# A change to a kernel

A Trainium2 kernel in raw Bass. Each change is traced through the code before it is run; then its result is given, and at the end why.

## The inputs

From the reference program:

~~~python
kernel_name = 'mk_adj_ffn_d1_adj_r2_70d53b'
~~~

The reference program's inputs, by name, type and shape:

~~~text
x: float32 [16, 512, 128]
adj: float32 [16, 512, 512]
L0_gnn_w_se: float32 [3, 128]
L0_gnn_b_se: float32 [3]
L0_gnn_conv1_w: float32 [128, 128, 1]
L0_gnn_bn1_g: float32 [128]
L0_gnn_bn1_b: float32 [128]
L0_gnn_bn1_m: float32 [128]
L0_gnn_bn1_v: float32 [128]
L0_gnn_conv2_w: float32 [128, 128, 17]
L0_gnn_bn2_g: float32 [128]
L0_gnn_bn2_b: float32 [128]
L0_gnn_bn2_m: float32 [128]
L0_gnn_bn2_v: float32 [128]
L0_gnn_w_msg: float32 [128, 128]
L0_gnn_b_msg: float32 [128]
L0_gnn_w_ih: float32 [384, 256]
L0_gnn_b_ih: float32 [384]
L0_gnn_w_hh: float32 [384, 128]
L0_gnn_b_hh: float32 [384]
L0_ffn_gamma: float32 [128]
L0_ffn_beta: float32 [128]
L0_ffn_Wr: float32 [128, 8]
L0_ffn_br: float32 [8]
L0_ffn_W1: float32 [8, 128, 256]
L0_ffn_b1: float32 [8, 256]
L0_ffn_W2: float32 [8, 256, 128]
L0_ffn_b2: float32 [8, 128]
~~~

## The kernel

This version passes the check below. Parts that the changes do not touch are left out, as marked.

~~~python
from contextlib import ExitStack
import numpy as np
import concourse.bass as bass
from concourse import mybir
F32 = mybir.dt.float32
F32R = mybir.dt.float32r
U32 = mybir.dt.uint32
I32 = mybir.dt.int32
ALU = mybir.AluOpType
ACT = mybir.ActivationFunctionType
AX = mybir.AxisListType
P = 128
GRAPHS = 16
NODES = 512
NT = NODES // P
TOKENS = GRAPHS * NODES
TAPS = 17
PAD = TAPS // 2
SPACE = 3
S_ROWS = [0, SPACE, 2 * SPACE, 3 * SPACE, 64, 64 + SPACE, 96, 96 + SPACE]
EXPERTS = 8
HALVES = 2
TOP = 2
EPS = 1e-5
TILE = 256
TT = TILE // P
SLOTS = 4
RING = 2 * SLOTS
DENSE = 2
ROUTED = GRAPHS - DENSE
TILES = ROUTED * NODES * TOP // TILE + EXPERTS - 1
LAST = TILES - (SLOTS * (ROUTED - 1) - (EXPERTS - 1))
STREAMED = SLOTS * (ROUTED - 1)
SPACED = 2
TAKEN = SLOTS * TILE
REGION = TOKENS + 4 * P
ROW = 144
R_W = P
R_ID = P + EXPERTS
DUMMY = EXPERTS * REGION
SE, CONV1, MSG = 0, 1, 2
CONV_A = 3
TAPS_A = (TAPS + 1) // 2
CONV_B = CONV_A + TAPS_A
TAPS_B = TAPS // 2
IH = CONV_B + TAPS_B
HH = IH + 6
CONV_S = HH + 3
SPLIT_BLOCKS = CONV_S + TAPS_B
W1 = HH + 3
W2 = W1 + 16
BLOCKS = W2 + 16
WCOLS = BLOCKS * P
HALF = NODES // 2
PADDED = NODES + 2 * PAD
(V_G1, V_G2, V_V1, V_V2, V_B1, V_B2, V_M1, V_M2, V_IH, V_HH, V_GAMMA, V_BETA, V_SE, V_EB1, V_BR, V_BM,
 V_WR, V_EB2) = (0, 1, 2, 3, 4, 5, 6, 7, 8, 11, 14, 15, 16, 17, 33, 33 + EXPERTS, 34 + EXPERTS, 34 + 2 * EXPERTS)
VCOLS = V_EB2 + EXPERTS
D_SC1, D_SC2, D_BI1, D_BI2, D_R, D_Z, D_P1, D_P2, D_N = range(9)
C_ID = 0
C_TRI = C_ID + P
C_DU = C_TRI + P
C_DV = C_DU + 1
C_IOTA = C_DV + 1
C_HALF = C_IOTA + EXPERTS + 1
C_BASE = C_HALF + 2 * NT
C_START = C_BASE + EXPERTS
C_TID = C_START + EXPERTS
C_STEP = C_TID + NT
C_TRI8 = C_STEP + LAST
C_OH = C_TRI8 + EXPERTS * EXPERTS
CCOLS = C_OH + EXPERTS * EXPERTS
W1COLS = 4 * P
X_B1 = 2 * P
X_B2 = X_B1 + HALVES
X_OH = X_B2 + 1
XCOLS = 272
ROUTER_GAP = 3
ROUTER_PRE = 12
ROUTER_STEPS = 20
DENSE_STEPS = 9
AT_SUM, AT_NORM, AT_ROUTE = 1, 6, 9
TAB_STEPS = 16
LAST_STEPS = 15
def constants():
    c = np.zeros((P, CCOLS), np.float32)
    c[:, C_ID:C_ID + P] = np.eye(P)
    c[:, C_TRI:C_TRI + P] = np.triu(np.ones((P, P)), 1)
    for i in range(SPACE):
        c[[2 * SPACE + i, 3 * SPACE + i], C_DU] = -1.0
        c[[SPACE + i, 3 * SPACE + i], C_DV] = -1.0
        c[2 * 32 + SPACE + i, C_DU] = -1.0
        c[3 * 32 + SPACE + i, C_DV] = -1.0
    c[:, C_IOTA:C_IOTA + EXPERTS] = np.arange(EXPERTS)
    c[:, C_IOTA + EXPERTS] = EXPERTS
    c[:, C_HALF:C_HALF + 2 * NT] = -0.5
    c[:, C_BASE:C_BASE + EXPERTS] = np.arange(EXPERTS) * REGION
    c[:, C_START:C_START + EXPERTS] = np.arange(EXPERTS) * REGION // P
    c[:, C_TID:C_TID + NT] = np.arange(P)[:, None] + P * np.arange(NT) - NODES
    c[:, C_STEP:C_STEP + LAST] = np.arange(LAST) * TILE
    c[:, C_TRI8:C_TRI8 + 64] = np.tril(np.ones((8, 8))).reshape(-1)
    c[:, C_OH:C_OH + 64] = np.eye(8).reshape(-1)
    return c
def pad_rows():
    r = np.zeros((SLOTS, TILE, ROW), np.float32)
    r[:, :, R_ID] = (TOKENS + np.arange(TILE)).astype(np.uint32).view(np.float32)
    return r.reshape(SLOTS * TILE, ROW)
def gnn_moe(nc, x, adj_t, weights, vectors, consts, pads, routed, w1_all, w2_all, out):
    x_v = x.rearrange("g (t p) d -> g p t d", p=P)
    adj_v = adj_t.rearrange("g (t p) n -> g p t n", p=P)
    out_v = out[0:TOKENS, :].rearrange("(g t p) d -> g p t d", p=P, t=NT)
    with ExitStack() as ctx:
        def sb(name, shape, dt=F32):
            return ctx.enter_context(nc.sbuf_tensor(name, shape, dt))
        def bank(name):
            return ctx.enter_context(nc.psum_tensor(name, [P, 512], F32))
        def sem(name):
            return ctx.enter_context(nc.semaphore(name))
        with ExitStack() as early:
            def once(name, shape, dt=F32):
                return early.enter_context(nc.sbuf_tensor(name, shape, dt))
            w_raw = once("w_raw", [P, (3 + TAPS + TAPS_B) * P])
            gates_raw = once("gates_raw", [P, 9 * P])
            w1_raw = once("w1_raw", [P, 16 * P])
            w1_s = once("w1_s", [P, EXPERTS, W1COLS], F32R)
            w2_s = once("w2_s", [P, EXPERTS, XCOLS])
            beta_b = once("beta_b", [P, P])
        xt = [sb(f"xt{i}", [P, TT, ROW]) for i in range(RING)]
        w1_t = [sb(f"w1_t{i}", [P, W1COLS], F32R) for i in range(RING)]
        w2_t = [sb(f"w2_t{i}", [P, XCOLS]) for i in range(RING)]
        yT = [sb(f"yT{i}", [P, TILE]) for i in range(2)]
        y_t = [sb(f"y_t{i}", [P, TT, P]) for i in range(RING)]
        xT_h = [sb(f"xT_h{i}", [P, TILE], F32R) for i in range(2)]
        xT_l = [sb(f"xT_l{i}", [P, TILE], F32R) for i in range(2)]
        ge = [sb(f"ge{i}", [P, HALVES, TILE]) for i in range(2)]
        pick_w = [sb(f"pick_w{i}", [P, TT, EXPERTS]) for i in range(4)]
        own_w = [sb(f"own_w{i}", [P, TT]) for i in range(4)]
        wd1 = [sb(f"wd1_{i}", [P, W1COLS], F32R) for i in range(2)]
        wd2 = [sb(f"wd2_{i}", [P, XCOLS]) for i in range(2)]
        xd_h = [sb(f"xd_h{i}", [P, NODES], F32R) for i in range(DENSE)]
        xd_l = [sb(f"xd_l{i}", [P, NODES], F32R) for i in range(DENSE)]
        late_end = sb("late_end", [P, 512])
        w_hi = sb("w_hi", [P, SPLIT_BLOCKS * P], F32R)
        w_lo = sb("w_lo", [P, SPLIT_BLOCKS * P], F32R)
        vec = sb("vec", [P, VCOLS])
        dv = sb("dv", [P, 10])
        cst = sb("cst", [P, CCOLS])
        tri_r = sb("tri_r", [P, P], F32R)
        ones_r = sb("ones_r", [P, P], F32R)
        wr_g = sb("wr_g", [P, EXPERTS])
        br_b = sb("br_b", [P, EXPERTS])
        x_ln = sb("x_ln", [P, NT, P])
        x_res = sb("x_res", [P, NT, P])
        adj = sb("adj", [P, NT, NODES])
        st = sb("st", [P, 2, NT, 6])
        mv = sb("mv", [P, 2, NT, 2])
        ve = sb("ve", [P, 2 * NT])
        spare = sb("spare", [P, 2])
        rs = sb("rs", [P, 2 * NT])
        nb = sb("nb", [P, NT])
        xl = sb("xl", [P, NT, P])
        xlT = sb("xlT", [P, NODES])
        xlT_h = sb("xlT_h", [P, NODES], F32R)
        xlT_l = sb("xlT_l", [P, NODES], F32R)
        h1 = sb("h1", [P, PADDED + 2])
        diff = sb("diff", [P, 2, PADDED // 2])
        cv_h = sb("cv_h", [P, 3, PADDED // 2], F32R)
        cv_l = sb("cv_l", [P, 3, PADDED // 2], F32R)
        u_s = sb("u_s", [P, NODES], F32R)
        v_s = sb("v_s", [P, NODES], F32R)
        msg_t = sb("msg_t", [P, NT, P])
        ex = sb("ex", [P, NT, NODES])
        s_f, msg_f = (ex[:, j, :] for j in range(1, 3))
        xc_h = sb("xc_h", [P, NODES], F32R)
        xc_l = sb("xc_l", [P, NODES], F32R)
        nm_h, nm_l = (tile[:, :, :].rearrange("p h m -> p (h m)")[:, 0:NODES] for tile in (cv_h, cv_l))
        tr = sb("tr", [P, NODES])
        tz = sb("tz", [P, NODES])
        both = tz[:, 0:HALF]
        gh = sb("gh", [P, NODES])
        gr = sb("gr", [P, NODES])
        nn = sb("nn", [P, NODES])
        xc = nn
        x1 = sb("x1", [P, NT, P])
        x1_d = [sb(f"x1_d{i}", [P, NT, P]) for i in range(DENSE - 1)] + [x1]
        w_d = [sb(f"w_d{i}", [P, NT, EXPERTS]) for i in range(DENSE)]
        row = sb("row", [P, NT, ROW])
        xnT = sb("xnT", [P, NODES])
        lg = sb("lg", [P, NT, EXPERTS])
        top = sb("top", [P, NT, 8])
        top_i = sb("top_i", [P, NT, 8], U32)
        pick = sb("pick", [P, NT, 2])
        gap = sb("gap", [P, NT])
        gap_t = sb("gap_t", [P, NT])
        w12 = sb("w12", [P, NT, 2])
        hot = sb("hot", [P, NT, 2, EXPERTS])
        hot_w = sb("hot_w", [P, NT, 2, EXPERTS])
        sel = sb("sel", [P, NT, EXPERTS], F32R)
        pre = sb("pre", [P, NT + 1, EXPERTS], F32R)
        tid = sb("tid", [P, NT])
        at_f = sb("at_f", [P, NT, 2])
        at_u = sb("at_u", [P, NT * 2], U32)
        t_c = sb("t_c", [1, EXPERTS], I32)
        t_q = sb("t_q", [1, EXPERTS], I32)
        t_a = sb("t_a", [1, EXPERTS])
        t_d = sb("t_d", [1, EXPERTS])
        t_tri = sb("t_tri", [1, EXPERTS, EXPERTS])
        t_cum = sb("t_cum", [1, EXPERTS])
        t_z = sb("t_z", [1, EXPERTS + 1])
        t_le = sb("t_le", [1, LAST, EXPERTS])
        t_e = sb("t_e", [1, LAST])
        t_oh = sb("t_oh", [1, LAST, EXPERTS + 1])
        t_s = sb("t_s", [1, LAST])
        t_mc = sb("t_mc", [1, EXPERTS + 1])
        t_tk = sb("t_tk", [1, EXPERTS])
        t_start = [sb(f"t_start{i}", [1, SLOTS], I32) for i in range(2)] + [sb("t_start_last", [1, LAST], I32)]
        t_expert = [sb(f"t_expert{i}", [1, SLOTS], I32) for i in range(2)] + [sb("t_expert_last", [1, LAST], I32)]
        t_pad = sb("t_pad", [1, EXPERTS], I32)
        parts = {
            "first": (SE, 3, w_raw[:, (TAPS + TAPS_B) * P:(TAPS + TAPS_B + 3) * P]),
            "conv_s": (CONV_S, TAPS_B, w_raw[:, TAPS * P:(TAPS + TAPS_B) * P]),
            "conv_a": (CONV_A, TAPS_A, w_raw[:, 0:TAPS_A * P]),
            "conv_b": (CONV_B, TAPS_B, w_raw[:, TAPS_A * P:TAPS * P]),
            "gates": (IH, 9, gates_raw[:]),
        }
        G0, G1, G2, H0, H1, Y, C2, M = (bank(n) for n in ("G0", "G1", "G2", "H0", "H1", "Y", "C2", "M"))
        DIST = (G2, G1, G0, M)
        LOGITS, RANKS, COUNTS = C2[:, 0:32], C2[:, 32:64], C2[:, 64:64 + EXPERTS]
        XT, HID, YO = (H1, G2), (H0, G0), (Y, G1)
        w_loaded, w_hi_done, w_lo_done = (
            {name: sem(f"{what}_{name}") for name in parts} for what in ("w_loaded", "w_hi", "w_lo"))
        vec_loaded, cst_loaded = sem("vec_loaded"), sem("cst_loaded")
        conv_summed = sem("conv_summed")
        zeroed, rows_set = sem("zeroed"), sem("rows_set")
        dv_step, dv_pow = sem("dv_step"), sem("dv_pow")
        w1_loaded, w2_loaded, w1_hi, w12_ready, w12_stored = map(
            sem, ("w1_loaded", "w2_loaded", "w1_hi", "w12_ready", "w12_stored"))
        beta_set, pe_br, br_set, pe_b1, b1_set = map(sem, ("beta_set", "pe_br", "br_set", "pe_b1", "b1_set"))
        pads_stored = sem("pads_stored")
        x_ln_loaded, x_res_loaded, adj_loaded, out_set, rows_out = map(
            sem, ("x_ln_loaded", "x_res_loaded", "adj_loaded", "out_set", "rows_out"))
        pe_xnT, pe_xT, pe_conv1, pe_s, pe_msg, pe_router, pe_dist, pe_rank, pe_conv2, pe_msgT = map(
            sem, ("pe_xnT", "pe_xT", "pe_conv1", "pe_s", "pe_msg", "pe_router", "pe_dist", "pe_rank",
                  "pe_conv2", "pe_msgT"))
        pe_conv_s = sem("pe_conv_s")
        pe_nmp, pe_r, pe_z, pe_hn, pe_n, pe_outT = map(sem, ("pe_nmp", "pe_r", "pe_z", "pe_hn", "pe_n", "pe_outT"))
        xnT_f32, xlT_f32, h1_f32, s_f32, msg_f32, msg_done, gap_tanh, uv_hi, exp_done = map(
            sem, ("xnT_f32", "xlT_f32", "h1_f32", "s_f32", "msg_f32", "msg_done", "gap_tanh", "uv_hi", "exp_done"))
        both_f32, xc_hi, nmp_hi, r_tanh, z_tanh, gh_f32, n_tanh = map(
            sem, ("both_f32", "xc_hi", "nmp_hi", "r_tanh", "z_tanh", "gh_f32", "n_tanh"))
        ln1_step, xl_ready, ln2_step, nb_done, xn_ready, x1_ready, rstd = map(
            sem, ("ln1_step", "xl_ready", "ln2_step", "nb_done", "xn_ready", "x1_ready", "rstd"))
        xlT_hi, xlT_split, odd_hi, odd_split = map(sem, ("xlT_hi", "xlT_split", "odd_hi", "odd_split"))
        rt_step, uv_split, a_prod, xc_pre, xc_split = map(
            sem, ("rt_step", "uv_split", "a_prod", "xc_pre", "xc_split"))
        diff_f32, diff_hi, diff_split = map(sem, ("diff_f32", "diff_hi", "diff_split"))
        nmp_split, gate_step, gru_step, xc_base = map(sem, ("nmp_split", "gate_step", "gru_step", "xc_base"))
        tab_step, xd_hi, xd_split = map(sem, ("tab_step", "xd_hi", "xd_split"))
        wd1_in = [sem(f"wd1_in{i}") for i in range(2)]
        wd2_in = [sem(f"wd2_in{i}") for i in range(2)]
        xt_in = [sem(f"xt_in{i}") for i in range(RING)]
        w1_in = [sem(f"w1_in{i}") for i in range(RING)]
        w2_in = [sem(f"w2_in{i}") for i in range(RING)]
        pe_xtT, xT_hi, xT_split, pe_h, gelu_done, pe_y, yT_done, pe_yT, own_step, own_done, y_done, added = map(
            sem, ("pe_xtT", "xT_hi", "xT_split", "pe_h", "gelu_done", "pe_y", "yT_done", "pe_yT", "own_step",
                  "own_done", "y_done", "added"))
        def hi(block, width=P):
            return w_hi[:, block * P:block * P + width]
        def lo(block, width=P):
            return w_lo[:, block * P:block * P + width]
        def is_graph(g, n):
            return isinstance(g, int) and g == n
        def flat(tile):
            return tile[:, :, :].rearrange("p t d -> p (t d)")
        def tile_of(at, j):
            g, pair, odd = at
            if j == SLOTS:
                return SLOTS * (g - 2), SLOTS * odd, 16 * pair
            return SLOTS * (g - 3) + j, SLOTS * (1 - odd) + j, 16 * (pair if odd else pair - 1)
        def x1_of(d):
            return x1 if d < ROUTED else x1_d[d - ROUTED]
        def router_first(d):
            return ROUTER_STEPS * min(d, ROUTED) + DENSE_STEPS * max(0, d - ROUTED)
        def last_items():
            dense = [(q, e, u) for q in range(DENSE) for e in range(EXPERTS) for u in range(NODES // TILE)]
            m, n, k = STREAMED, STREAMED, 0
            while n < STREAMED + LAST or k < len(dense):
                if n < STREAMED + LAST:
                    yield m, n, n % RING, 16 * (n // RING + 1)
                    m, n = m + 1, n + 1
                if n > STREAMED + SPACED or n == STREAMED + LAST:
                    for q, e, u in dense[k:k + 2]:
                        yield m, q, e, u, k // 2
                        m, k = m + 1, k + 1
        items = list(last_items())
        def bank_set(m):
            return 0 if m < STREAMED else m % 2
        def is_tile(item):
            return len(item) == 4
        def last_of_load(k):
            return max(item[0] for item in items if not is_tile(item) and item[4] == k)
        def run(iteration):
            for g in range(GRAPHS):
                iteration((g, g // 2, g % 2), tail=g > 0, more=g < GRAPHS - 1, moe=g > 2)
        block = ctx.enter_context(nc.Block())
        @block.sync
        def _(sp):
            def load(name):
                first, blocks, raw = parts[name]
                sp.dma_start(raw, weights[:, first * P:(first + blocks) * P]).then_inc(w_loaded[name], 16)
            sp.dma_start(x_ln[:], x_v[0]).then_inc(x_ln_loaded, 16)
            sp.dma_start(vec[:], vectors).then_inc(vec_loaded, 16)
            sp.dma_start(cst[:], consts).then_inc(cst_loaded, 16)
            for name in ("first", "conv_a", "conv_b"):
                load(name)
            sp.dma_start(adj[:], adj_v[0]).then_inc(adj_loaded, 16)
            load("gates")
            sp.dma_start(w1_raw[:], weights[:, W1 * P:(W1 + 16) * P]).then_inc(w1_loaded, 16)
            sp.dma_start(w2_s[:, :, 0:2 * P],
                         weights[:, W2 * P:(W2 + 16) * P].rearrange("p (e h) -> p e h", e=EXPERTS)).then_inc(w2_loaded, 16)
            sp.dma_start(routed[DUMMY:DUMMY + SLOTS * TILE, :], pads).then_inc(pads_stored, 16)
            sp.dma_start(out[TOKENS:TOKENS + TILE, :], pads[0:TILE, 0:P]).then_inc(out_set, 16)
            def tile_loads(j, at, e):
                sp.dma_start(xt[j][:], routed[bass.ds(at, TILE), :].rearrange("(t p) c -> p t c", p=P)).then_inc(
                    xt_in[j], 16)
                sp.dma_start(w1_t[j][:].bitcast(F32), w1_all[bass.ds(e, 1), :, :].rearrange("e p h -> p (e h)")).then_inc(
                    w1_in[j], 16)
                sp.dma_start(w2_t[j][:], w2_all[bass.ds(e, 1), :, :].rearrange("e p h -> p (e h)")).then_inc(w2_in[j], 16)
            def choice(table, i):
                at = sp.value_load(t_start[table][0:1, i:i + 1], min_val=0, max_val=DUMMY + (SLOTS - 1) * TILE)
                e = sp.value_load(t_expert[table][0:1, i:i + 1], min_val=0, max_val=EXPERTS - 1)
                return at, e
            def dense_loads(k):
                if k >= 2:
                    sp.wait_ge(pe_y, last_of_load(k - 2) + 1)
                    sp.wait_ge(yT_done, last_of_load(k - 2) + 1)
                e = k % EXPERTS
                sp.dma_start(wd1[k % 2][:].bitcast(F32), w1_all[e, :, :]).then_inc(wd1_in[k % 2], 16)
                sp.dma_start(wd2[k % 2][:], w2_all[e, :, :]).then_inc(wd2_in[k % 2], 16)
            def iteration(at, tail, more, moe):
                g, pair, odd = at
                d = g - 1
                def slot(j):
                    if g >= 4:
                        sp.wait_ge(added, 16 * TT * (SLOTS * (g - 4) + j + 1))
                    tile_loads(SLOTS * odd + j, *chosen[j])
                if g == 1:
                    sp.wait_ge(w12_ready, 2)
                    sp.dma_start(w1_all.rearrange("e p h -> p e h"), w1_s[:].bitcast(F32)).then_inc(w12_stored, 16)
                    sp.dma_start(w2_all.rearrange("e p h -> p e h"), w2_s[:]).then_inc(w12_stored, 16)
                if tail:
                    sp.wait_ge(x1_ready, d + 1)
                    if d < ROUTED:
                        sp.dma_start(out_v[d], x1[:]).then_inc(out_set, 16)
                if more:
                    sp.wait_ge(a_prod, NT * g + NT)
                    sp.dma_start(adj[:], adj_v[g + 1]).then_inc(adj_loaded, 16)
                if g < GRAPHS - 2:
                    sp.wait_ge(xl_ready, g + 2)
                    sp.dma_start(x_ln[:], x_v[g + 2]).then_inc(x_ln_loaded, 16)
                if 2 <= g <= ROUTED:
                    sp.wait_ge(tab_step, TAB_STEPS * (g - 1))
                sp.dma_start(x_res[:], x_v[g]).then_inc(x_res_loaded, 16)
                if g == 2:
                    sp.wait_ge(w12_stored, 32)
                    sp.wait_ge(pads_stored, 16)
                if 2 <= g <= ROUTED:
                    chosen = [choice(odd, j) for j in range(SLOTS)]
                    sp.wait_ge(rows_out, 16 * NT * TOP * (g - 1))
                    for j in range(SLOTS):
                        slot(j)
            sp.wait_ge(xl_ready, 1)
            sp.dma_start(x_ln[:], x_v[1]).then_inc(x_ln_loaded, 16)
            run(iteration)
            for k in range(2):
                dense_loads(k)
            sp.wait_ge(tab_step, TAB_STEPS * (ROUTED - 1) + LAST_STEPS)
            for e in range(EXPERTS):
                at = sp.value_load(t_pad[0:1, e:e + 1], min_val=e * REGION, max_val=e * REGION + TOKENS)
                sp.dma_start(routed[bass.ds(at, TILE), :], pads[0:TILE, :]).then_inc(pads_stored, 16)
            sp.wait_ge(rows_out, 16 * NT * TOP * ROUTED)
            sp.wait_ge(pads_stored, 16 * (EXPERTS + 1))
            def last_loads(n):
                at, e = choice(2, n - STREAMED)
                sp.wait_ge(added, 16 * TT * (n - RING + 1))
                tile_loads(n % RING, at, e)
            n, k = STREAMED, 2
            while n < STREAMED + LAST or k < DENSE * EXPERTS:
                if n < STREAMED + LAST:
                    last_loads(n)
                    n += 1
                if k < DENSE * EXPERTS and n >= STREAMED + 6:
                    dense_loads(k)
                    k += 1
            for q in range(DENSE):
                sp.wait_ge(y_done, last_of_load((q + 1) * EXPERTS - 1) + 1)
                sp.dma_start(out_v[ROUTED + q], x1_d[q][:]).then_inc(out_set, 16)
            sp.wait_ge(out_set, 16 * (GRAPHS + 1))
            sp.wait_ge(added, 16 * TT * (STREAMED + LAST))
        @block.tensor
        def _(pe):
            ident = cst[:, C_ID:C_ID + P]
            def product(psum, w, rhs_h, rhs_l, start=True, stop=True):
                pe.matmul(psum, hi(w), rhs_h, start=start, stop=False)
                pe.matmul(psum, hi(w), rhs_l, start=False, stop=False)
                return pe.matmul(psum, lo(w), rhs_h, start=False, stop=stop)
            def transposes(psum, tile):
                for t in range(NT):
                    last = pe.transpose(psum[:, t * P:(t + 1) * P], tile[:, t * P:(t + 1) * P], ident)
                return last
            def row_transposes(psum, tile, blocks):
                for t in range(blocks):
                    last = pe.transpose(psum[:, t * P:(t + 1) * P], tile[:, t, 0:P], ident)
                return last
            def conv_sum(a, b):
                for i in range(a, b):
                    w = CONV_S + i if i < TAPS_B else CONV_A + i
                    last = product(C2[:, 0:HALF], w, cv_h[:, 2, i:i + HALF], cv_l[:, 2, i:i + HALF],
                                   start=(i == 0), stop=(i == TAPS_A - 1))
                if b == TAPS_A:
                    last.then_inc(pe_conv_s, 1)
            def conv_diff(a, b):
                for k in range(a, b):
                    h, i = divmod(k, TAPS_A)
                    last = product(C2[:, h * HALF:(h + 1) * HALF], CONV_A + k, cv_h[:, h, i:i + HALF],
                                   cv_l[:, h, i:i + HALF], start=(i == 0), stop=(k in (TAPS_A - 1, TAPS - 1)))
                if b == TAPS:
                    last.then_inc(pe_conv2, 1)
            def dist(j):
                pe.matmul(DIST[j][:], u_s[:, j * P:(j + 1) * P], v_s[:], start=True, stop=True).then_inc(pe_dist, 1)
            def turn(n, j, loads, s=0, free=1):
                pe.wait_ge(xt_in[j], loads)
                if n > 0:
                    pe.wait_ge(xT_split, n + 1 - free)
                row_transposes(XT[s], xt[j], TT).then_inc(pe_xtT, 1)
            def hidden_products(psum, w, x_h, x_l):
                for h in range(HALVES):
                    half = psum[:, h * TILE:(h + 1) * TILE]
                    pe.matmul(half, w[:, h * P:(h + 1) * P], x_h, start=True, stop=False)
                    pe.matmul(half, w[:, h * P:(h + 1) * P], x_l, start=False, stop=False)
                    last = pe.matmul(half, w[:, (2 + h) * P:(3 + h) * P], x_h, start=False, stop=True)
                last.then_inc(pe_h, 1)
            def hidden(n, j, loads, m=None):
                m = n if m is None else m
                pe.wait_ge(xT_split, n + 1)
                pe.wait_ge(w1_in[j], loads)
                if m > 0:
                    pe.wait_ge(gelu_done, m if m <= STREAMED else m - 1)
                hidden_products(HID[bank_set(m)], w1_t[j], xT_h[n % 2][:], xT_l[n % 2][:])
            def dense_hidden(m, q, e, u, k):
                pe.wait_ge(xd_split, q + 1)
                pe.wait_ge(wd1_in[k % 2], 16 * (k // 2 + 1))
                pe.wait_ge(gelu_done, m - 1)
                cols = slice(u * TILE, (u + 1) * TILE)
                hidden_products(HID[bank_set(m)], wd1[k % 2], xd_h[q][:, cols], xd_l[q][:, cols])
            def second(m, w2):
                pe.wait_ge(gelu_done, m + 1)
                if m > 0:
                    pe.wait_ge(y_done, m if m <= STREAMED else m - 1)
                for h in range(HALVES):
                    last = pe.matmul(YO[bank_set(m)][:, 0:TILE], w2[:, h * P:(h + 1) * P], ge[m % 2][:, h, :],
                                     start=(h == 0), stop=(h == HALVES - 1))
                last.then_inc(pe_y, 1)
            def back(m):
                pe.wait_ge(yT_done, m + 1)
                for t in range(TT):
                    last = pe.transpose(YO[bank_set(m)][:, TILE + t * P:TILE + (t + 1) * P],
                                        yT[m % 2][:, t * P:(t + 1) * P], ident)
                last.then_inc(pe_yT, 1)
            def first(g):
                pe.wait_ge(xlT_split, g + 1)
                if not is_graph(g, 0):
                    pe.wait_ge(nmp_split, g)
                product(G0[:], CONV1, xlT_h[:], xlT_l[:]).then_inc(pe_conv1, 1)
            def head(g):
                if not is_graph(g, 0):
                    pe.wait_ge(r_tanh, g)
                product(G2[:], SE, xlT_h[:], xlT_l[:]).then_inc(pe_s, 1)
                if not is_graph(g, 0):
                    pe.wait_ge(z_tanh, g)
                product(G1[:], MSG, xlT_h[:], xlT_l[:]).then_inc(pe_msg, 1)
            def iteration(at, tail, more, moe):
                g, pair, odd = at
                d = g - 1
                def tile_a(j):
                    if moe:
                        hidden(*tile_of(at, j))
                    if (moe and (j < SLOTS - 1 or more)) or (g == 2 and j == SLOTS - 1):
                        turn(*tile_of(at, j + 1))
                    if moe and not is_graph(tile_of(at, j)[0], 0):
                        back(tile_of(at, j)[0] - 1)
                def tile_b(j):
                    if moe:
                        second(tile_of(at, j)[0], w2_t[tile_of(at, j)[1]])
# ... lines 495 to 599 left out
            g = GRAPHS - 1
            back(STREAMED - 1)
            pe.wait_ge(nmp_split, GRAPHS)
            pe.wait_ge(r_tanh, GRAPHS)
            pe.wait_ge(z_tanh, GRAPHS)
            for i in range(-2, len(items) + 1):
                if i + 2 < len(items) and is_tile(items[i + 2]):
                    m, n, j, loads = items[i + 2]
                    turn(n, j, loads, bank_set(m), 1 + (n > STREAMED))
                if 0 <= i + 1 < len(items):
                    if is_tile(items[i + 1]):
# ... lines 611 to 632 left out
        def _(act):
            def w_hi_part(name):
                first, blocks, raw = parts[name]
                if name == "conv_s":
                    act.wait_ge(conv_summed, 1)
                else:
                    act.wait_ge(w_loaded[name], 16)
                nc.scalar.copy(w_hi[:, first * P:(first + blocks) * P], raw).then_inc(w_hi_done[name], 1)
            def turned(n, s=0, before=None):
                act.wait_ge(pe_xtT, n + 1)
                if n >= 2:
                    act.wait_ge(pe_h, n - 1 if before is None else before + 1)
                nc.scalar.copy(xT_h[n % 2][:], XT[s][:, 0:TILE]).then_inc(xT_hi, 1)
            def gelu(m, w2):
                act.wait_ge(pe_h, m + 1)
                if m >= 2:
                    act.wait_ge(pe_y, m - 1)
                for h in range(HALVES):
                    last = nc.scalar.activation(ge[m % 2][:, h, :], HID[bank_set(m)][:, h * TILE:(h + 1) * TILE], ACT.Gelu,
                                                bias=w2[:, X_B1 + h:X_B1 + h + 1])
                last.then_inc(gelu_done, 1)
            def results(m, w2):
                act.wait_ge(pe_y, m + 1)
                if m >= 2:
                    act.wait_ge(pe_yT, m - 1)
                nc.scalar.activation(yT[m % 2][:], YO[bank_set(m)][:, 0:TILE], ACT.Identity,
                                     bias=w2[:, X_B2:X_B2 + 1]).then_inc(yT_done, 1)
            def normalized_rows(d):
                act.wait_ge(nb_done, d + 1)
                if d > 0:
                    act.wait_ge(rows_out, 16 * NT * TOP * min(d, ROUTED))
                else:
                    act.wait_ge(zeroed, 2)
                for t in range(NT):
                    last = nc.scalar.activation(row[:, t, 0:P], x1_of(d)[:, t, :], ACT.Identity, scale=rs[:, t:t + 1],
                                                bias=nb[:, t:t + 1])
                last.then_inc(xn_ready, 1)
            def gap_weights(d):
                act.wait_ge(rt_step, router_first(d) + ROUTER_GAP)
                nc.scalar.activation(gap_t[:], gap[:], ACT.Tanh, scale=0.5).then_inc(gap_tanh, 1)
            def turned_hi(graph):
                act.wait_ge(pe_xT, graph + 1)
                nc.scalar.copy(xlT_h[:], M[:]).then_inc(xlT_hi, 1)
            def first(g):
                act.wait_ge(pe_conv1, g + 1)
                if not is_graph(g, 0):
                    act.wait_ge(diff_split, g)
                nc.scalar.activation(h1[:, PAD:PAD + NODES], G0[:], ACT.Relu, scale=dv[:, D_SC1:D_SC1 + 1],
                                     bias=dv[:, D_BI1:D_BI1 + 1]).then_inc(h1_f32, 1)
            def iteration(at, tail, more, moe):
                g, pair, odd = at
                d = g - 1
                def tile_turned(j):
                    if (moe and (j < SLOTS or more)) or (g == 2 and j == SLOTS):
                        turned(tile_of(at, j)[0])
                def tile_gelu(j):
                    if moe:
                        n, slot, loads = tile_of(at, j)
                        act.wait_ge(w2_in[slot], loads)
                        gelu(n, w2_t[slot])
                def tile_results(j):
                    n = tile_of(at, 0)[0] + j
                    if moe and n >= 0:
                        results(n, w2_t[n % RING])
# ... lines 697 to 770 left out
            d = GRAPHS - 1
            results(STREAMED - 1, w2_t[(STREAMED - 1) % RING])
            number = {item[1]: item[0] for item in items if is_tile(item)}
            for i in range(-2, len(items)):
# ... lines 775 to 790 left out
                if i == AT_NORM:
                    act.wait_ge(pe_xnT, d + 1)
                    act.wait_ge(xd_split, DENSE - 1)
                    nc.scalar.copy(xnT[:], C2[:]).then_inc(xnT_f32, 1)
                if i == AT_ROUTE + 1:
                    gap_weights(d)
        @block.gpsimd
        def _(pool):
            def w_lo_part(name):
                first, blocks, raw = parts[name]
                cols = slice(first * P, (first + blocks) * P)
                pool.wait_ge(w_hi_done[name], 1)
                nc.gpsimd.tensor_tensor(w_lo[:, cols], raw, w_hi[:, cols].bitcast(F32),
                                        ALU.subtract).then_inc(w_lo_done[name], 1)
            def add(n, m=None):
                j = n % RING
                pool.wait_ge(y_done, (n if m is None else m) + 1)
                if n > 0:
                    pool.wait_ge(added, 16 * TT * n)
                for t in range(TT):
                    nc.gpsimd.indirect_dma_start(
                        out=out, out_offset=bass.IndirectOffsetOnAxis(
                            ap=xt[j][:, t, R_ID:R_ID + 1].bitcast(U32), axis=0),
                        in_=y_t[j][:, t, :], in_offset=None, compute_op=ALU.add).then_inc(added, 16)
            def powers(a, b):
                nc.gpsimd.tensor_tensor(rs[:, a:b], ve[:, a:b], cst[:, C_HALF:C_HALF + b - a], ALU.pow).then_inc(rstd, 1)
# ... lines 817 to 819 left out
                def tile_add(j):
                    n = tile_of(at, 0)[0] + j
                    if moe and n >= 0:
                        add(n)
# ... lines 824 to 865 left out
            run(iteration)
            add(STREAMED - 1)
            pool.wait_ge(out_set, 16 * (ROUTED + 1))
            for item in items:
                if is_tile(item):
                    add(item[1], item[0])
                if item[0] == STREAMED:
                    pool.wait_ge(ln2_step, 3 * GRAPHS)
                    powers(0, NT)
        @block.vector
        def _(dve):
            def w_lo_part(name):
                first, blocks, raw = parts[name]
                cols = slice(first * P, (first + blocks) * P)
                dve.wait_ge(w_hi_done[name], 1)
                nc.vector.tensor_tensor(w_lo[:, cols], raw, w_hi[:, cols].bitcast(F32),
                                        ALU.subtract).then_inc(w_lo_done[name], 1)
            def split(src, dst_h, dst_l, hi_done, lo_done, g):
                nc.vector.tensor_copy(dst_h, src).then_inc(hi_done, 1)
                dve.wait_ge(hi_done, g + 1)
                nc.vector.tensor_tensor(dst_l, src, dst_h.bitcast(F32), ALU.subtract).then_inc(lo_done, 1)
            def stack(tile, src, pattern, a=0, b=P):
                return nc.vector.scalar_tensor_tensor(out=tile[a:b, :], in0=tile[a:b, :].bitcast(F32),
                                                      scalar=cst[a:b, pattern:pattern + 1], in1=src[a:b, :],
                                                      op0=ALU.mult, op1=ALU.add)
            def over(ap, axis, shape):
                return ap.unsqueeze(axis).broadcast_to(shape)
            def carry_wait():
                nc.vector.memset(spare[:], 0.0)
            def statistics(src, which, step, g, scale, bias):
                for t in range(NT):
                    last = nc.vector.bn_stats(st[:, which, t, :], src[:, t, :])
                last.then_inc(step, 1)
                dve.wait_ge(step, 3 * g + 1)
                carry_wait()
                for t in range(NT):
                    last = nc.vector.bn_aggr(mv[:, which, t, :], st[:, which, t, :])
                last.then_inc(step, 1)
                dve.wait_ge(step, 3 * g + 2)
                nc.vector.tensor_scalar(ve[:, which * NT:(which + 1) * NT], mv[:, which, :, 1], scale, bias, ALU.mult,
                                        ALU.add).then_inc(step, 1)
            def statistics_x(graph):
                dve.wait_ge(x_ln_loaded, 16 * graph + 16)
                statistics(x_ln, 1, ln1_step, graph, 1.0, EPS)
            def normalize_x(graph):
                dve.wait_ge(rstd, graph + 1)
                for t in range(NT):
                    last = nc.vector.tensor_scalar(xl[:, t, :], x_ln[:, t, :], mv[:, 1, t, 0:1],
                                                   rs[:, NT + t:NT + t + 1], ALU.subtract, ALU.mult)
                last.then_inc(xl_ready, 1)
            def split_lo(graph):
                dve.wait_ge(xlT_hi, graph + 1)
                nc.vector.tensor_tensor(xlT_l[:], M[:], xlT_h[:].bitcast(F32), ALU.subtract).then_inc(xlT_split, 1)
            def router_steps(d):
                done = [0]
                def step(instruction, wait=True):
                    done[0] += 1
                    instruction.then_inc(rt_step, 1)
                    if wait:
                        dve.wait_ge(rt_step, router_first(d) + done[0])
# ... lines 926 to 951 left out
                def chosen_weights():
                    dve.wait_ge(gap_tanh, d + 1)
                    nc.vector.tensor_scalar(w12[:, :, 0], gap_t[:], 0.5, 0.5, ALU.mult, ALU.add)
                    step(nc.vector.tensor_scalar(w12[:, :, 1], gap_t[:], -0.5, 0.5, ALU.mult, ALU.add))
                    w12s = w12[:, :, :].rearrange("p t k -> p (t k)")
                    step(nc.vector.tensor_tensor(hot_w[:, :, :, :].rearrange("p t k e -> p (t k) e"),
                                                 hot[:, :, :, :].rearrange("p t k e -> p (t k) e"),
                                                 over(w12s, 2, [P, NT * 2, EXPERTS]), ALU.mult))
                    step(nc.vector.tensor_tensor(w_d[d - ROUTED][:], hot_w[:, :, 0, :], hot_w[:, :, 1, :], ALU.add))
                    assert done[0] == DENSE_STEPS
# ... lines 962 to 983 left out
            def table_steps(d, tiles, table):
                start, expert = t_start[table], t_expert[table]
                first = TAB_STEPS * d
                done = [0]
                every = tiles == LAST
                def step(instruction, wait=True):
                    done[0] += 1
                    instruction.then_inc(tab_step, 1)
                    if wait:
                        dve.wait_ge(tab_step, first + done[0])
                def count():
                    step(nc.vector.tensor_scalar(t_c[:], COUNTS[0:1, :], float(TILE - 1) if every else 0.0, None,
                                                 ALU.add), wait=False)
# ... lines 997 to 1031 left out
            def table_of(d):
                return table_steps(d, LAST, 2) if d == ROUTED - 1 else table_steps(d, SLOTS, d % 2)
            def operands_lo(g):
                dve.wait_ge(uv_hi, g + 1)
                stack(u_s, s_f, C_DU, 0, 96)
                stack(v_s, s_f, C_DV, 0, 64)
                stack(v_s, s_f, C_DV, 96, P).then_inc(uv_split, 1)
            def tile_lo(n, s=0):
                dve.wait_ge(xT_hi, n + 1)
                nc.vector.tensor_tensor(xT_l[n % 2][:], XT[s][:, 0:TILE], xT_h[n % 2][:].bitcast(F32),
                                        ALU.subtract).then_inc(xT_split, 1)
            def own_weight(n, j, loads):
                dve.wait_ge(w2_in[j], loads)
                dve.wait_ge(xt_in[j], loads)
                nc.vector.tensor_tensor(pick_w[n % 4][:], xt[j][:, :, R_W:R_W + EXPERTS],
                                        over(w2_t[j][:, X_OH:X_OH + EXPERTS], 1, [P, TT, EXPERTS]),
                                        ALU.mult).then_inc(own_step, 1)
                dve.wait_ge(own_step, n + 1)
                nc.vector.tensor_reduce(own_w[n % 4][:], pick_w[n % 4][:], AX.X, ALU.add).then_inc(own_done, 1)
            def weigh(n, m=None):
                m = n if m is None else m
                dve.wait_ge(pe_yT, m + 1)
                dve.wait_ge(own_done, n + 1)
                nc.vector.tensor_tensor(y_t[n % RING][:],
                                        YO[bank_set(m)][:, TILE:2 * TILE].rearrange("p (t d) -> p t d", t=TT),
                                        over(own_w[n % 4][:], 2, [P, TT, P]), ALU.mult).then_inc(y_done, 1)
# ... lines 1058 to 1070 left out
            def dense_split(q):
                dve.wait_ge(xnT_f32, ROUTED + q + 1)
                nc.vector.tensor_copy(xd_h[q][:], xnT[:]).then_inc(xd_hi, 1)
                dve.wait_ge(xd_hi, q + 1)
                nc.vector.tensor_tensor(xd_l[q][:], xnT[:], xd_h[q][:].bitcast(F32), ALU.subtract).then_inc(xd_split, 1)
            def residual_sum(d, out_t):
                dve.wait_ge(pe_outT, d + 1)
                dve.wait_ge(x_res_loaded, 16 * d + 16)
                if x1_of(d) is x1:
                    dve.wait_ge(out_set, 16 * min(d, ROUTED) + 16)
                if d > 0:
                    dve.wait_ge(xn_ready, d)
                nc.vector.scalar_tensor_tensor(out=flat(x1_of(d)), in0=out_t[:], scalar=0.5, in1=flat(x_res), op0=ALU.mult,
                                               op1=ALU.add).then_inc(x1_ready, 1)
                dve.wait_ge(x1_ready, d + 1)
                statistics(x1_of(d), 0, ln2_step, d, 1.0 + EPS, EPS * EPS)
            def shift(d, powers_done):
                dve.wait_ge(rstd, powers_done)
                nc.vector.scalar_tensor_tensor(out=nb[:], in0=mv[:, 0, :, 0], scalar=-1.0, in1=rs[:, 0:NT],
                                               op0=ALU.mult, op1=ALU.mult).then_inc(nb_done, 1)
            def first(g):
                dve.wait_ge(h1_f32, g + 1)
                split(h1[:, 1:PADDED:2], cv_h[:, 2, :], cv_l[:, 2, :], odd_hi, odd_split, g)
            def differences(g):
                nc.vector.tensor_tensor(diff[:, 0, :], h1[:, 0:PADDED:2], h1[:, 1:PADDED:2], ALU.subtract)
                nc.vector.tensor_tensor(diff[:, 1, :], h1[:, 2:PADDED + 2:2], h1[:, 1:PADDED:2],
                                    ALU.subtract).then_inc(diff_f32, 1)
                dve.wait_ge(diff_f32, g + 1)
                split(diff[:], cv_h[:, 0:2, :], cv_l[:, 0:2, :], diff_hi, diff_split, g)
            def iteration(at, tail, more, moe):
# ... lines 1101 to 1122 left out
                def tile_split(j):
                    if (moe and (j < SLOTS or more)) or (g == 2 and j == SLOTS):
                        tile_lo(tile_of(at, j)[0])
                def tile_own(j):
                    if moe:
                        own_weight(*tile_of(at, j))
                def tile_weigh(j):
                    n = tile_of(at, 0)[0] + j
                    if moe and n >= 0:
                        weigh(n)
# ... lines 1133 to 1249 left out
            for i in range(-2, len(items) + 1):
# ... lines 1251 to 1266 left out
                if i == AT_NORM + 1:
                    dense_split(DENSE - 1)
                if i == AT_ROUTE + 1:
                    choose(M[:, 0:NT * EXPERTS])
                if i == AT_ROUTE + 2:
                    place()
def kernel(**inputs):
# ... lines 1274 to 1279 left out
    def put(block, value):
        w[:value.shape[0], block * P:block * P + value.shape[1]] = value
# ... lines 1282 to 1324 left out
    args = [nc.dram_tensor(n, t.shape, F32, kind="ExternalInput").ap() for n, t in arrays.items()]
    routed = nc.dram_tensor("routed", (DUMMY + SLOTS * TILE, ROW), F32, kind="Internal").ap()
    w1_all = nc.dram_tensor("w1_all", (EXPERTS, P, W1COLS), F32, kind="Internal").ap()
    w2_all = nc.dram_tensor("w2_all", (EXPERTS, P, XCOLS), F32, kind="Internal").ap()
    out = nc.dram_tensor("out", (TOKENS + TILE, P), F32, kind="ExternalOutput").ap()
# ... lines 1330 to 1333 left out
~~~

## The check

Each version is built for the chip and then run in the instruction-level simulator with its race detector on. The run must end, and the outputs must be finite and agree with the reference within bounds. A version can fail by a data race, a semaphore race, a deadlock, NaN or inf, wrong values, a read of memory that it has not written, or a refusal by the build. The simulator fills memory that was never written with NaN and refuses most reads of bytes that still belong to an earlier tile. The race detector takes semaphore waits and drains, with what follows from them, as order. Queue order serves between TensorE's matmuls and transposes, except in the row-tile case below; on another engine it does not order a compute instruction's write after an earlier compute instruction's read, whatever the distance. It also counts as data races, when nothing orders them, two engines on one PSUM bank and 32-partition quadrant, reads included; two matmuls from different row tiles of one tiling mode into one bank and quadrant; and two Pool instructions in which different Q7 cores both read or both write the same 16 partitions, the cores being counted from each operand's start partition. A wait on an engine's compute instruction covers its earlier compute instructions. Most reads of SBUF or PSUM bytes last written under another tensor's name are refused, padding included.

## Change 1, to the kernel above

~~~diff
--- before.py
+++ after.py
@@ -26,7 +26,7 @@
 TT = TILE // P
 SLOTS = 4
 RING = 2 * SLOTS
-DENSE = 2
+DENSE = 1
 ROUTED = GRAPHS - DENSE
 TILES = ROUTED * NODES * TOP // TILE + EXPERTS - 1
 LAST = TILES - (SLOTS * (ROUTED - 1) - (EXPERTS - 1))
~~~

### Trace

1. The diff has one hunk: `DENSE` goes 2 → 1. Derived: `ROUTED` 14 → 15; `TILES` 63 → 15·512·2/256+7 = 67; `LAST` = 67−(4·14−7) = 18, as before (63−45 = 18); `STREAMED` 52 → 56. It touches the lists `xd_h`, `xd_l`, `w_d`, `x1_d`, the item list, all waits that use `ROUTED` or `STREAMED`, and the ring slots of the tail tiles.

2. Does the SBUF layout move under the early tensors? The early set holds 14336+4608+8192+16384+8704+512 = 52736 B per partition. The late set up to `ge` holds 9216+16384+8704+2048+8192+2048+2048+4096 = 52736 B. The shrunk lists `xd_h` and `xd_l` come after that point, so aliasing between early and late tensors is unchanged, and total space falls.

3. Do indices stay legal? `x1_d` becomes `[x1]`, and `x1_of(15)` gives `x1_d[0]`. `w_d[d - ROUTED]` for d = 15 is `w_d[0]`. The dense list has 1·8·2 = 16 entries, so items number 34, beyond `AT_ROUTE + 2` = 11. `LAST` is 18, so constants and tables keep their width. No printed index leaves its list.

4. Is reuse of `x1` for graph 15 ordered? `residual_sum(15)` waits `out_set` for 16·15+16 = 256. SP stores `out_v[d]` for d = 0..14, which is 15 stores, plus the initial one: 16·16 = 256. That wait can be met.

5. Which tiles does SP load during the iterations? The condition is `2 <= g <= ROUTED`, now g = 2..15, four slots each: 14·4 = 56 tiles, n = 0..55. First trip g = 2 uses slots 0..3; middle g = 8 slots 0..3; last g = 15 (odd = 1) slots 4..7, n = 52..55. Its wait is `added` ≥ 32·(44+j+1), i.e. tiles 44..47, the previous holders of those slots. No overwrite race there. The table used is `odd`, which is (g−2)%2, the parity that `table_of` wrote.

6. Which tiles do the compute engines consume in the iterations? `moe` is g > 2, and `tile_of` gives `SLOTS * (g - 3) + j`. At g = 3, n = 0..3. At g = 8, n = 20..23. At the last, g = 15, n = 48..51. `run` stops at `GRAPHS` = 16, so nothing has g = 16. Under `DENSE` = 2, `STREAMED` = 52 matched these 52 tiles exactly; now 56 are loaded and 52 consumed.

7. Does the lookahead take up 52..55? In `tile_a`, the turn of the next tile needs `j < SLOTS - 1 or more`; at g = 15 `more` is false, so tile 52 is not turned. ACT `tile_turned` and DVE `tile_split` have the same guard, `j < SLOTS or more`. The `j == SLOTS` case of `tile_of` gives n = 4(g−2), which at g = 15 would be 52, and it is guarded off.

8. Does the tail take them? `last_items` starts `m, n, k = STREAMED, STREAMED, 0`, so its first tile is 56. The tail of the tensor engine begins with `back(STREAMED - 1)`, now `back(55)`, which does `pe.wait_ge(yT_done, 56)`. `yT_done` is incremented once per `results`.

9. Can ACT supply it? Inside iterations `tile_results` has the base `tile_of(at, 0)[0]`, 48 at g = 15, plus j. The printed calls into `second`, the sole source of `pe_y`, go by `tile_of(at, j)[0]`, reaching 51, so `pe_y` stops at 52. ACT's tail then runs `results(STREAMED - 1, ...)`, i.e. `act.wait_ge(pe_y, 56)`. PE waits for ACT's `yT_done` and ACT waits for PE's `pe_y`: a cycle. Parts of `iteration` are left out, but their helpers bound the tile numbers.

10. Other queues agree. Pool's `add(STREAMED - 1)` waits `y_done` ≥ 56, which cannot come without tiles 52..55. SP's `last_loads(60)` needs `added` for 53 tiles and also stops.

11. Could something fail earlier? Graph 14 is now routed in g = 15; its scheduling is in left-out lines (`iteration`, `place`, `tables`), and nothing is claimed about it. Slots 4..7 loaded for 52..55 are protected by step 5, and SP's `last_loads(56)` waits `added` for tile 48 before refilling slot 0. No printed line gives a race or a refused operand before the stop.

12. The stall in steps 8 and 9 holds on every schedule, since four tiles fall between the iterations and the tail. The forecast is a hang at `back(55)` and `results(55)`, with a failure in the unprinted scheduling lines as the smaller alternative.

Verdict before the run: it deadlocks (chance of passing: 2 in 100).

### Result

The version deadlocked.

~~~text
DeadlockException: Deadlock detected!
simulate(): machine quiescent with 9 timeline(s) still parked — deadlock:
  Core 0: PE waits for ACT, ACT waits for PE.
  Core 0: PE is stuck at I-6679 (Matmult, kernel.py:467): yT_done (Sem231) is 51 and must be >= 56. ACT I-8715 (Activation, kernel.py:658) would add 1, but comes 1 instruction after I-8714, where ACT is stuck; 34 more instructions would add to it.
  Core 0: ACT is stuck at I-8714 (EventSemaphore, just before kernel.py:658): pe_y (Sem230) is 52 and must be >= 56. PE I-6717 (Matmult, kernel.py:461) would add 1, but comes 28 instructions after I-6679, where PE is stuck; 33 more instructions would add to it.
  Core 0: SP is stuck at I-2105 (TensorLoad, kernel.py:379): tab_step (Sem194) is 225 and must be >= 239. Everything found on this core that adds to it has run; DVE I-13042 (TensorScalarPtr, kernel.py:995) is the last in program order.
  Core 0: DVE is stuck at I-13065 (EventSemaphore, just before kernel.py:1055): pe_yT (Sem232) is 51 and must be >= 52. PE I-6680 (Matmult, kernel.py:467) would add 1, but comes 1 instruction after I-6679, where PE is stuck; 34 more instructions would add to it.
  Core 0: PL is stuck at I-9975 (EventSemaphore, just before kernel.py:811): y_done (Sem235) is 51 and must be >= 56. DVE I-13066 (TensorTensor, kernel.py:1055) would add 1, but comes 1 instruction after I-13065, where DVE is stuck; 34 more instructions would add to it.
~~~

## Trying a fix

Steps 8 and 9 found it: PE's `yT_done` (51, needs 56) is `back(55)`, ACT's `pe_y` (52, needs 56) is `results(55)`. SP's `tab_step` 225 against 239 shows graph 14's table stopping after `count`; its 14 remaining steps, and a dense start after graph 15's router, are also owed.

~~~diff
--- before.py
+++ after.py
@@ -31,6 +31,7 @@
 TILES = ROUTED * NODES * TOP // TILE + EXPERTS - 1
 LAST = TILES - (SLOTS * (ROUTED - 1) - (EXPERTS - 1))
-STREAMED = SLOTS * (ROUTED - 1)
-SPACED = 2
+LOADED = SLOTS * (ROUTED - 1)
+STREAMED = SLOTS * (GRAPHS - 3)
+SPACED = 12
 TAKEN = SLOTS * TILE
 REGION = TOKENS + 4 * P
@@ -285,9 +286,9 @@
             dense = [(q, e, u) for q in range(DENSE) for e in range(EXPERTS) for u in range(NODES // TILE)]
             m, n, k = STREAMED, STREAMED, 0
-            while n < STREAMED + LAST or k < len(dense):
-                if n < STREAMED + LAST:
+            while n < LOADED + LAST or k < len(dense):
+                if n < LOADED + LAST:
                     yield m, n, n % RING, 16 * (n // RING + 1)
                     m, n = m + 1, n + 1
-                if n > STREAMED + SPACED or n == STREAMED + LAST:
+                if n > STREAMED + SPACED or n == LOADED + LAST:
                     for q, e, u in dense[k:k + 2]:
                         yield m, q, e, u, k // 2
@@ -382,13 +383,13 @@
             sp.wait_ge(pads_stored, 16 * (EXPERTS + 1))
             def last_loads(n):
-                at, e = choice(2, n - STREAMED)
+                at, e = choice(2, n - LOADED)
                 sp.wait_ge(added, 16 * TT * (n - RING + 1))
                 tile_loads(n % RING, at, e)
-            n, k = STREAMED, 2
-            while n < STREAMED + LAST or k < DENSE * EXPERTS:
-                if n < STREAMED + LAST:
+            n, k = LOADED, 2
+            while n < LOADED + LAST or k < DENSE * EXPERTS:
+                if n < LOADED + LAST:
                     last_loads(n)
                     n += 1
-                if k < DENSE * EXPERTS and n >= STREAMED + 6:
+                if k < DENSE * EXPERTS and n >= STREAMED + SPACED + 4:
                     dense_loads(k)
                     k += 1
@@ -397,5 +398,5 @@
                 sp.dma_start(out_v[ROUTED + q], x1_d[q][:]).then_inc(out_set, 16)
             sp.wait_ge(out_set, 16 * (GRAPHS + 1))
-            sp.wait_ge(added, 16 * TT * (STREAMED + LAST))
+            sp.wait_ge(added, 16 * TT * (LOADED + LAST))
         @block.tensor
         def _(pe):
@@ -1030,6 +1031,14 @@
                     assert done[0] == TAB_STEPS
                 return count, tables
+            made = {}
             def table_of(d):
-                return table_steps(d, LAST, 2) if d == ROUTED - 1 else table_steps(d, SLOTS, d % 2)
+                made[d] = table_steps(d, LAST, 2) if d == ROUTED - 1 else table_steps(d, SLOTS, d % 2)
+                return made[d]
+            def finish(part):
+                if callable(part):
+                    part = part()
+                if isinstance(part, (list, tuple)):
+                    for each in part:
+                        finish(each)
             def operands_lo(g):
                 dve.wait_ge(uv_hi, g + 1)
@@ -1265,4 +1274,6 @@
                 if i == AT_SUM + 2:
                     shift(d, GRAPHS + 2)
+                if i == -2:
+                    finish(made[ROUTED - 1][1:])
                 if i == AT_NORM + 1:
                     dense_split(DENSE - 1)
~~~

The tail now consumes tiles 52 to 73, while SP's last table still starts at 56. Dense items begin at index 13, after `dense_split` at 7 and `place` at 11. The table's remaining steps run from the tail. The main risk is the unprinted return value of `table_steps`, taken here as `count` followed by callables; left-out code that scatters graph 14's rows may also need a tail part. Both weigh heavily. Chance of passing: 30 in 100.

The patched version passed the check.

The run confirms the cure in the simulator; the patched version was not run on a chip. `DENSE` stays 1. The waits in `back(STREAMED - 1)` and `results(STREAMED - 1)` now ask for 52, which the iterations and the tail can supply, and SP's wait for 239 is unchanged. Dense items now follow thirteen tail tiles, not three. The try calls the return value of `table_steps` unprinted, but a context line of its own diff shows `return count, tables`. What `tables` does, and where the iterations call it, stands in left-out lines, so the table hunk rests on them. No run tested the `SPACED` hunk or the table hunk alone.

## Why change 1 failed

The rule comes from `tile_of` and `run`: the iterations carry `SLOTS * (GRAPHS - 3)` = 52 tiles as far as `second`, and the tail, which also completes the last of them, has to take its first new tile at that number. SP's streamed loads and the last table's first tile go by `SLOTS * (ROUTED - 1)` instead. While `DENSE` was 2 both counts were 52, so one name served for both. With 1 they part, and each user needs its own count.

A second rule concerns SP, which is stuck on its own. The last table belongs to graph `ROUTED - 1`, and all its steps have to be issued before SP reads it. Before the change that was graph 13, with iteration 15 still to come; now it is graph 14, likely cut off after `count` because the lines that go on with it belong to an iteration that `run` never makes. Those lines are not printed.

A third follows from `dense_hidden`, which waits for `xd_split`: with graph 15 the sole dense graph, that count first rises at `AT_NORM + 1`. A chip would hang too, since the waits can never be met.

The trace in hindsight. The forecast was right. Steps 6 to 9 decided it: 56 tiles loaded, 52 consumed, then the wait of 56 on each side.

Step 10 is false in "SP's `last_loads(60)` needs `added` for 53 tiles and also stops". SP never reaches `last_loads`: it is stuck earlier, on `tab_step`. The trace never tested that wait, a second missing count. The patched version keeps the threshold of 239 and issues the steps that meet it.

Step 3 checked the length of the item list but not when its dense items may begin. Step 9 admits that parts of `iteration` are left out, and step 11 leaves the routing of graph 14 open. The message's counts of 52 and 51 bear out step 9, and its 225 against 239 shows that the last table's steps are not all issued.

To carry over. When a constant that looks free also sets the boundary between a pipelined loop and its tail, check that the number of items the loop takes up, from its own index formula and trip count, equals the number the tail assumes. Check each queue's tail waits against the increments issued, including those of table steps.
